# A change to a kernel

A Trainium2 kernel in Tile for eight cores. Each change is traced through the code before it is run; then its result is given, and at the end why.

## The inputs

From the reference program:

~~~python
kernel_name = 'mk_macaron_d1_jaxref_r8_60652c'
_drawn_inputs = setup_float32
def setup_float32(seed: int=0):
    np.random.seed(seed)
    _w = jnp.asarray
    def _L0_attn_setup():
        import jax, jax.numpy as jnp
        import numpy as np
        B, S, D = (4, 256, 128)
        key = jax.random.key(0)
        k1, k2, k3, k4 = jax.random.split(key, 4)
        x = jax.random.normal(k1, (B, S, D), dtype=jnp.float32)
        Qw = jax.random.normal(k2, (D, D), dtype=jnp.float32) / 40
        Kw = jax.random.normal(k3, (D, D), dtype=jnp.float32) / 40
        Vw = jax.random.normal(k4, (D, D), dtype=jnp.float32) / 40
        return {'x': x, 'Qw': Qw, 'Kw': Kw, 'Vw': Vw}
    _L0_attn_in = _L0_attn_setup()
    def _L0_ffn_setup():
        import jax, jax.numpy as jnp
        import numpy as np
        B, S, D, H, E = (2, 256, 128, 512, 8)
        key = jax.random.key(0)
        k0, k1, k2, k3 = jax.random.split(key, 4)
        x = jax.random.normal(k0, (B, S, D), dtype=jnp.float32)
        router_w = jax.random.normal(k1, (E, D), dtype=jnp.float32) * 0.02
        w1 = jax.random.normal(k2, (E, D, H), dtype=jnp.float32) * 0.02
        w2 = jax.random.normal(k3, (E, H, D), dtype=jnp.float32) * 0.02
        return {'x': x, 'router_w': router_w, 'w1': w1, 'w2': w2}
    _L0_ffn_in = _L0_ffn_setup()
    _d = {'L0_attn_x': _L0_attn_in['x'], 'L0_attn_Qw': _L0_attn_in['Qw'], 'L0_attn_Kw': _L0_attn_in['Kw'], 'L0_attn_Vw': _L0_attn_in['Vw'], 'L0_ffn_router_w': _L0_ffn_in['router_w'], 'L0_ffn_w1': _L0_ffn_in['w1'], 'L0_ffn_w2': _L0_ffn_in['w2']}
    _x0 = _d['L0_attn_x']
    _d['L0_attn_x'] = jax.random.normal(jax.random.fold_in(jax.random.key(0), 1), (4, 512, 128), dtype=_x0.dtype)
    del _x0
    return _d
def setup_float32(seed=0):
    import zlib
    import numpy as np
    out = dict(_drawn_inputs(seed))
    spreads = {}
    factors = {'L0_attn_Qw': 8.0, 'L0_attn_Kw': 8.0}
    for name, (base, spread) in spreads.items():
        noise = np.random.default_rng([zlib.crc32(name.encode()), seed]).standard_normal(out[name].shape)
        drawn = base * np.exp(spread * noise) if base else spread * noise
        out[name] = jnp.asarray(drawn.astype(out[name].dtype))
    for name, factor in factors.items():
        out[name] = (out[name] * factor).astype(out[name].dtype)
    return out
def setup_inputs():
    return {k: jnp.asarray(v).astype(jnp.bfloat16) for k, v in setup_float32(0).items()}
~~~

## The kernel

This version passes the check below.

~~~python
import contextlib
import concourse.bass as bass
import concourse.tile as tile
from concourse import mybir
from concourse.libnrt import PhysicalAddress, get_dma_mask_from_physical, logical_to_physical_core_id
BF = mybir.dt.bfloat16
F32 = mybir.dt.float32
U32 = mybir.dt.uint32
ALU = mybir.AluOpType
ACTF = mybir.ActivationFunctionType
AX = mybir.AxisListType
ET = mybir.EngineType
NEG = -1.0e30
E_ = 8
STEP = 0.54
def input_shard_spec():
    return {"L0_attn_x": (("core_a", "core_b"), None, None)}
def route(arm, rank):
    log = arm.logical - arm.logical % 8 + rank
    phys = logical_to_physical_core_id(log, arm.node_id_4)
    dst = PhysicalAddress.from_phys(phys, node_id=arm.node_id_4)
    return dict(pid=dst.pnc, routing_id=dst.rid,
                dma_engine_mask=get_dma_mask_from_physical(int(arm) % 128, phys))
def kernel(tc, ins, outs):
    nc = tc.nc
    out = outs[0]
    x, qw, kw, vw = (ins[k] for k in ("L0_attn_x", "L0_attn_Qw", "L0_attn_Kw", "L0_attn_Vw"))
    rw, w1, w2 = (ins[k] for k in ("L0_ffn_router_w", "L0_ffn_w1", "L0_ffn_w2"))
    with contextlib.ExitStack() as st:
        const = st.enter_context(tc.tile_pool(name="const", bufs=1))
        work = st.enter_context(tc.tile_pool(name="work", bufs=2))
        hpool = st.enter_context(tc.tile_pool(name="hpool", bufs=4))
        ph = st.enter_context(tc.tile_pool(name="ph", bufs=3, space=bass.MemoryType.PSUM))
        py = st.enter_context(tc.tile_pool(name="py", bufs=2, space=bass.MemoryType.PSUM))
        pt = st.enter_context(tc.tile_pool(name="pt", bufs=3, space=bass.MemoryType.PSUM))
        def ct(shape, dt, name):
            return const.tile(shape, dt, name=name)
        xt = ct([128, 2, 2, 128], BF, "xt")
        rwt = ct([8, 128], BF, "rwt")
        qkv = ct([128, 3, 128], BF, "qkv")
        w1t = [ct([128, 512], BF, f"w1_{e}") for e in range(E_)]
        w2t = [ct([128, 4, 128], BF, f"w2_{e}") for e in range(E_)]
        ident = ct([128, 128], BF, "ident")
        mhalf = ct([128, 2], F32, "mhalf")
        iot = ct([128, 8], F32, "iot")
        ones = ct([128, 128], BF, "ones")
        mk = ct([128, 2, 128], BF, "mk")
        mkT = ct([128, 2, 128], BF, "mkT")
        pm = ct([128, 2, 128], BF, "pm")
        V = ct([128, 4, 129], BF, "V")
        rwT = ct([128, 8], BF, "rwT")
        Mt = ct([128, 128], BF, "Mt")
        qkT = ct([128, 2, 128], BF, "qkT")
        x1 = ct([128, 2, 128], F32, "x1")
        x2 = ct([128, 2, 128], F32, "x2")
        xT1 = ct([128, 2, 128], BF, "xT1")
        xT3 = ct([128, 2, 128], BF, "xT3")
        qT = ct([128, 2, 128], BF, "qT")
        own = [ct([128, 128], BF, f"own{t}") for t in range(2)]
        prr = [ct([128, 128], BF, f"prr{t}") for t in range(2)]
        allo = [ct([128, 8, 128], BF, f"allo{t}") for t in range(2)]
        wu = ct([128, 1], F32, "wu")
        for t in range(2):
            nc.vector.memset(allo[t][:], 0.0)
        with tc.collective(replica_groups=[list(range(8))],
                           shared_outs=[prr[0][:], prr[1][:], allo[0][:], allo[1][:]], sems=4) as cc, \
                tc.manual_schedule(engines={ET.PE, ET.Activation, ET.DVE, ET.Pool, ET.SP}):
            nc.sync.dma_start(out=xt[:].rearrange("p t h d -> p t (h d)"),
                              in_=x[:, :, :].rearrange("b (t p h) d -> p (b t) (h d)", t=2, h=2))
            nc.scalar.dma_start(out=w1t[0][:], in_=w1[0, :, :])
            nc.scalar.dma_start(out=rwt[:], in_=rw[:, :])
            nc.sync.dma_start(out=w2t[0][:], in_=w2[0, :, :].rearrange("(p c) d -> p c d", c=4))
            for e in range(1, E_):
                nc.sync.dma_start(out=w1t[e][:], in_=w1[e, :, :])
                nc.sync.dma_start(out=w2t[e][:], in_=w2[e, :, :].rearrange("(p c) d -> p c d", c=4))
                if e == 5:
                    for i, w in enumerate((qw, kw, vw)):
                        nc.sync.dma_start(out=qkv[:, i, :], in_=w[:, :])
            vpid = nc.vector.partition_id()
            hv = nc.vector.snap(vpid % 2)
            nc.gpsimd.memset(ident[:], 0.0)
            nc.gpsimd.memset(mhalf[:], -0.5)
            nc.gpsimd.affine_select(out=ident[:], in_=ident[:], compare_op=ALU.not_equal, fill=1.0, base=0,
                                    pattern=[[-1, 128]], channel_multiplier=1)
            nc.gpsimd.iota(out=iot[:], pattern=[[1, 8]], base=0, channel_multiplier=0,
                           allow_small_or_imprecise_dtypes=True)
            nc.scalar.activation(out=wu[:], in_=mhalf[:, 0:1], func=ACTF.Gelu)
            def late_consts():
                nc.gpsimd.memset(ones[:], 1.0)
                nc.gpsimd.memset(V[:, :, 128:129], 1.0)
                for m, s in ((mk, 1), (mkT, -1)):
                    nc.gpsimd.memset(m[:], 0.0)
                    for i in range(2):
                        nc.gpsimd.affine_select(out=m[:, i, :], in_=m[:, i, :], compare_op=ALU.is_ge, fill=NEG,
                                                base=i - 1, pattern=[[-s, 128]], channel_multiplier=s)
            def rw_transpose():
                rps = pt.tile([128, 8], BF, name="rps", tag="pt")
                nc.tensor.transpose(rps[:], rwt[:], ident[:8, :8])
                nc.vector.tensor_copy(out=rwT[:], in_=rps[:])
            events = []
            def at(t, fn):
                events.append((t, len(events), fn))
            def ln(T, src, dst, after=None):
                c = {}
                def a():
                    c["mv"] = work.tile([128, 2], F32, name="mv")
                    c["rstd"] = work.tile([128, 1], F32, name="rstd")
                    bs = work.tile([128, 6], F32, name="bs")
                    nc.vector.bn_stats(out=bs[:], in_=src)
                    nc.vector.bn_aggr(out=c["mv"][:], in_=bs[:])
                    nc.vector.tensor_scalar(out=c["rstd"][:], in0=c["mv"][:, 1:2], scalar1=1e-5, scalar2=None,
                                            op0=ALU.add)
                def b():
                    nc.gpsimd.tensor_tensor(out=c["rstd"][:], in0=c["rstd"][:], in1=mhalf[:, 0:1], op=ALU.pow)
                def d():
                    c["xn"] = work.tile([128, 128], BF, name="xn")
                    nc.vector.tensor_scalar(out=c["xn"][:], in0=src, scalar1=c["mv"][:, 0:1], scalar2=c["rstd"][:],
                                            op0=ALU.subtract, op1=ALU.mult)
                def e():
                    c["tp"] = pt.tile([128, 128], BF, name="tp", tag="pt")
                    nc.tensor.transpose(c["tp"][:], c["xn"][:], ident[:])
                def f():
                    nc.vector.tensor_copy(out=dst, in_=c["tp"][:])
                at(T, a)
                at(T + 0.45, b)
                at(T + 1.05, d)
                at(T + 1.35, e)
                at(T + 1.5, f)
                return T + 1.75
            def router(T, xT, cw):
                c = {}
                def mm():
                    c["lp"] = pt.tile([128, 8], F32, name="lp", tag="pt")
                    nc.tensor.matmul(c["lp"][:], lhsT=xT, rhs=rwT[:], start=True, stop=True)
                def top():
                    for n, sh, dt in (("mx", 8, F32), ("ix", 8, U32), ("ixf", 2, F32), ("lg", 8, F32), ("th", 8, F32),
                                      ("ps", 8, F32), ("z", 1, F32), ("s", 1, F32), ("ck", 2, F32)):
                        c[n] = work.tile([128, sh], dt, name=n)
                    c["oh"] = work.tile([128, 2, 8], F32, name="oh")
                    nc.vector.tensor_copy(out=c["lg"][:], in_=c["lp"][:])
                    nc.vector.max(out=c["mx"][:], in_=c["lg"][:])
                    nc.vector.tensor_scalar(out=c["th"][:], in0=c["mx"][:], scalar1=c["mx"][:, 0:1], scalar2=None,
                                            op0=ALU.subtract)
                def tanh():
                    nc.scalar.activation(out=c["th"][:], in_=c["th"][:], func=ACTF.Tanh, scale=0.5)
                def idx():
                    nc.vector.max_index(out=c["ix"][:], in_max=c["mx"][:], in_values=c["lg"][:])
                    nc.vector.tensor_copy(out=c["ixf"][:], in_=c["ix"][:, 0:2])
                def fin():
                    th, ps, z, s, ck, oh = (c[n] for n in ("th", "ps", "z", "s", "ck", "oh"))
                    nc.vector.tensor_scalar(out=ps[:], in0=th[:], scalar1=-1.0, scalar2=1.0, op0=ALU.mult, op1=ALU.add)
                    nc.vector.reciprocal(out=ps[:], in_=ps[:])
                    nc.vector.scalar_tensor_tensor(out=ps[:], in0=th[:], scalar=1.0, in1=ps[:], op0=ALU.add,
                                                   op1=ALU.mult)
                    nc.vector.tensor_reduce(out=z[:], in_=ps[:], axis=AX.X, op=ALU.add)
                    nc.vector.tensor_tensor(out=s[:], in0=ps[:, 0:1], in1=ps[:, 1:2], op=ALU.add)
                    nc.vector.scalar_tensor_tensor(out=s[:], in0=z[:], scalar=1e-9, in1=s[:], op0=ALU.mult,
                                                   op1=ALU.add)
                    nc.vector.reciprocal(out=s[:], in_=s[:])
                    nc.vector.tensor_scalar(out=ck[:], in0=ps[:, 0:2], scalar1=s[:], scalar2=0.5, op0=ALU.mult,
                                            op1=ALU.mult)
                    for k in range(2):
                        nc.vector.tensor_scalar(out=oh[:, k, :], in0=iot[:], scalar1=c["ixf"][:, k:k + 1],
                                                scalar2=ck[:, k:k + 1], op0=ALU.is_equal, op1=ALU.mult)
                    nc.vector.tensor_tensor(out=cw[:], in0=oh[:, 0, :], in1=oh[:, 1, :], op=ALU.add)
                at(T, mm)
                at(T + 0.15, top)
                at(T + 0.6, tanh)
                at(T + 0.65, idx)
                at(T + 1.0, fin)
                return T + 2.6
            class Piece:
                def __init__(self, src, xT, cw, res):
                    self.src, self.xT, self.cw, self.res = src, xT, cw, res
                    self.acc, self.y, self.hT = src, None, {}
                def head(self, e):
                    h = ph.tile([128, 4, 128], F32, name="h", tag="ph")
                    for c in range(4):
                        nc.tensor.matmul(h[:, c, :], lhsT=w1t[e][:].rearrange("d (m c) -> d c m", c=4)[:, c, :],
                                         rhs=self.xT, start=True, stop=True)
                    hT = hpool.tile([128, 4, 128], BF, name="hT")
                    nc.scalar.activation(out=hT[:], in_=h[:], func=ACTF.Gelu)
                    self.hT[e] = hT
                def tail(self, e):
                    if e % 2 == 0:
                        self.y = py.tile([128, 2, 128], F32, name="y", tag="py")
                    hT = self.hT.pop(e)
                    y = self.y
                    for c in range(4):
                        nc.tensor.matmul(y[:, e % 2, :], lhsT=hT[:, c, :], rhs=w2t[e][:, c, :],
                                         start=(c == 0), stop=(c == 3))
                    if e % 2:
                        for k in (e - 1, e):
                            if k == E_ - 1:
                                nacc = self.res
                            else:
                                nt = work.tile([128, 128], F32, name="acc", tag="acc", bufs=4)
                                nacc = nt[:]
                            nc.vector.scalar_tensor_tensor(out=nacc, in0=y[:, k % 2, :], scalar=self.cw[:, k:k + 1],
                                                           in1=self.acc, op0=ALU.mult, op1=ALU.add)
                            self.acc = nacc
            def ffn(T, steps, step=STEP, lag=2):
                end = {}
                for i, (p, e) in enumerate(steps):
                    at(T + i * step, lambda p=p, e=e: p.head(e))
                    at(T + (i + lag) * step + 0.01, lambda p=p, e=e: p.tail(e))
                    end[p] = T + (i + lag) * step + 1.0
                return end
            def exchange(t):
                for arm in tc.SwitchCoreId([ET.Pool], n=256):
                    r = route(arm, (arm.logical % 8) ^ 1)
                    cc.remote_dma(prr[t][:], own[t][:], remote_sem=cc.sems[t], **r)
                    cc.wait_inc(cc.sems[t], bin(r["dma_engine_mask"]).count("1"), acquire=[prr[t][:]])
            def gather(t):
                for arm in tc.SwitchCoreId([ET.Pool], n=256):
                    rank = arm.logical % 8
                    if rank:
                        cc.remote_dma(allo[t][:, rank, :], allo[t][:, 0, :], remote_sem=cc.sems[2 + t],
                                      **route(arm, 0))
                    else:
                        n = 0
                        for r in range(1, 8):
                            src = logical_to_physical_core_id(arm.logical + r, arm.node_id_4)
                            n += bin(get_dma_mask_from_physical(src, int(arm) % 128)).count("1")
                        cc.wait_inc(cc.sems[2 + t], n, acquire=[allo[t][:]])
                ov = out[:, :, :].rearrange("b (t p h) d -> t p b (h d)", t=2, h=2)[t]
                nc.sync.dma_start(out=ov, in_=allo[t][:].rearrange("p (b h) d -> p b (h d)", h=2))
            def build_M():
                qps = pt.tile([128, 2, 128], BF, name="qps", tag="pt")
                for i in range(2):
                    nc.tensor.transpose(qps[:, i, :], qkv[:, i, :], ident[:])
                nc.vector.tensor_copy(out=qkT[:], in_=qps[:])
                mps = pt.tile([128, 128], F32, name="mps", tag="pt")
                nc.tensor.matmul(mps[:], lhsT=qkT[:, 0, :], rhs=qkT[:, 1, :], start=True, stop=True)
                nc.vector.tensor_scalar(out=Mt[:], in0=mps[:], scalar1=float(128 ** -0.5), scalar2=None, op0=ALU.mult)
            def peer_masks():
                nc.vector.tensor_copy(out=pm[:, 0, :], in_=mk[:, bass.ds(hv, 1), :])
                nc.vector.tensor_copy(out=pm[:, 1, :], in_=mkT[:, bass.ds(hv, 1), :])
            def attn(T, t, xfer):
                c = {}
                ks = [(own[0], mk[:, 1, :], mkT[:, 1, :]), (prr[0], pm[:, 0, :], pm[:, 1, :])]
                if t:
                    ks = [(own[0], None, None), (prr[0], None, None)] + \
                         [(own[1], mk[:, 1, :], mkT[:, 1, :]), (prr[1], pm[:, 0, :], pm[:, 1, :])]
                n = len(ks)
                q = qT[:, t, :]
                def scores(i):
                    key, m, _ = ks[i]
                    nc.tensor.matmul(c["S"][:, i, :], lhsT=q, rhs=key[:], start=True, stop=m is None)
                    if m is not None:
                        nc.tensor.matmul(c["S"][:, i, :], lhsT=ident[:], rhs=m, start=False, stop=True)
                def scoresT(i):
                    key, _, mT = ks[i]
                    nc.tensor.matmul(c["ST"][:, i, :], lhsT=key[:], rhs=q, start=(i == 0), stop=False)
                    if mT is not None:
                        nc.tensor.matmul(c["ST"][:, i, :], lhsT=ident[:], rhs=mT, start=False, stop=False)
                def value(i):
                    c["v"] = pt.tile([128, 128], F32, name="vp", tag="pt")
                    nc.tensor.matmul(c["v"][:], lhsT=ks[i][0][:], rhs=qkv[:, 2, :], start=True, stop=True)
                    nc.vector.tensor_copy(out=V[:, i, 0:128], in_=c["v"][:])
                def p1():
                    c["q"] = pt.tile([128, 128], F32, name="qp", tag="pt")
                    nc.tensor.matmul(c["q"][:], lhsT=Mt[:], rhs=own[t][:], start=True, stop=True)
                    nc.vector.tensor_copy(out=q, in_=c["q"][:])
                    value(n - 2)
                def p2():
                    c["S"] = pt.tile([128, n, 128], F32, name="S", tag="pt")
                    c["ST"] = pt.tile([128, n, 128], F32, name="ST", tag="pt")
                    for i in range(n - 1):
                        scores(i)
                        scoresT(i)
                def p3():
                    scores(n - 1)
                    scoresT(n - 1)
                    nm = work.tile([128, 1], F32, name="nm")
                    dg = work.tile([128, 128], BF, name="dg")
                    nc.vector.tensor_reduce(out=nm[:], in_=c["S"][:].rearrange("p a b -> p (a b)"), axis=AX.X,
                                            op=ALU.max, negate=True)
                    nc.vector.tensor_scalar(out=dg[:], in0=ident[:], scalar1=nm[:], scalar2=None, op0=ALU.mult)
                    c["dg"] = dg
                    value(n - 1)
                def p4():
                    nc.tensor.matmul(c["ST"][:], lhsT=ones[:],
                                     rhs=c["dg"][:].unsqueeze(1).to_broadcast([128, n, 128]), start=False, stop=True)
                    c["PT"] = work.tile([128, n, 128], BF, name=f"PT{t}")
                    nc.scalar.activation(out=c["PT"][:], in_=c["ST"][:], func=ACTF.Exp)
                def p5():
                    o = pt.tile([128, 129], F32, name="o", tag="pt")
                    for i in range(n):
                        nc.tensor.matmul(o[:], lhsT=c["PT"][:, i, :], rhs=V[:, i, :], start=(i == 0),
                                         stop=(i == n - 1))
                    rl = work.tile([128, 1], F32, name="rl")
                    nc.vector.reciprocal(out=rl[:], in_=o[:, 128:129])
                    nc.vector.scalar_tensor_tensor(out=x2[:, t, :], in0=o[:, 0:128], scalar=rl[:], in1=x1[:, t, :],
                                                   op0=ALU.mult, op1=ALU.add)
                at(T, lambda: exchange(t))
                at(T + 0.05, p1)
                at(T + 0.4, p2)
                at(T + xfer, p3)
                at(T + xfer + 0.95 + 0.3 * t, p4)
                at(T + xfer + 1.5 + 0.5 * t, p5)
                return T + xfer + 2.2 + 0.5 * t
            def chain(T, t, cw):
                T = ln(T, x1[:, t, :], own[t][:])
                T = attn(T, t, 1.4)
                T = ln(T, x2[:, t, :], xT3[:, t, :])
                router(T + 0.02, xT3[:, t, :], cw)
                return T
            cw1 = [ct([128, 8], F32, f"cw1_{t}") for t in range(2)]
            cw3 = [ct([128, 8], F32, f"cw3_{t}") for t in range(2)]
            xsrc = [xt[:, t, bass.ds(hv, 1), :].rearrange("p a d -> p (a d)") for t in range(2)]
            A1 = Piece(xsrc[0], xT1[:, 0, :], cw1[0], x1[:, 0, :])
            B1 = Piece(xsrc[1], xT1[:, 1, :], cw1[1], x1[:, 1, :])
            A2 = Piece(x2[:, 0, :], xT3[:, 0, :], cw3[0], allo[0][:, 0, :])
            B2 = Piece(x2[:, 1, :], xT3[:, 1, :], cw3[1], allo[1][:, 0, :])
            T0 = 2.3
            at(0.0, rw_transpose)
            Ta = ln(T0, xsrc[0], xT1[:, 0, :])
            router(Ta + 0.02, xT1[:, 0, :], cw1[0])
            Tb = ln(T0 + 0.6, xsrc[1], xT1[:, 1, :])
            at(Ta, late_consts)
            router(Ta + 2.4, xT1[:, 1, :], cw1[1])
            at(Ta + 2.9, peer_masks)
            s1 = [(A1, 0), (A1, 1), (B1, 0), (A1, 2), (A1, 3), (B1, 1), (A1, 4), (A1, 5), (B1, 2), (A1, 6), (A1, 7)] + \
                 [(B1, e) for e in range(3, 8)]
            end = ffn(Ta + 0.05, s1)
            at(Ta + 10 * STEP, build_M)
            Ta = chain(end[A1], 0, cw3[0])
            Tb = chain(end[B1], 1, cw3[1])
            end = ffn(Ta, [(A2, e) for e in range(8)] + [(B2, e) for e in range(8)])
            at(end[A2], lambda: gather(0))
            at(end[B2], lambda: gather(1))
            for _, _, fn in sorted(events, key=lambda v: v[:2]):
                fn()
~~~

## The check

Each version is built for the chip and then run in the instruction-level simulator with its race detector on. The run must end, and the outputs must be finite and agree with the reference within bounds. A version can fail by a data race, a semaphore race, a deadlock, NaN or inf, wrong values, a read of memory that it has not written, or a refusal by the build. The simulator fills memory that was never written with NaN and refuses most reads of bytes that still belong to an earlier tile. Tile gives a tile its slot at its first write; tiles of one tag take their slots in the order in which the code first writes them, while other ready work may be reordered; a deadlock over slots is found when the kernel is built.

## Change 1, to the kernel above

~~~diff
--- before.py
+++ after.py
@@ -12,7 +12,8 @@
 ET = mybir.EngineType
 NEG = -1.0e30
 E_ = 8
-STEP = 0.54
+STEP = 0.5
+GROUPS = ((0, 2), (2, 4), (4, 6), (6, 7), (7, 8))
 def input_shard_spec():
     return {"L0_attn_x": (("core_a", "core_b"), None, None)}
 def route(arm, rank):
@@ -31,8 +32,7 @@
         work = st.enter_context(tc.tile_pool(name="work", bufs=2))
         hpool = st.enter_context(tc.tile_pool(name="hpool", bufs=4))
         ph = st.enter_context(tc.tile_pool(name="ph", bufs=3, space=bass.MemoryType.PSUM))
-        py = st.enter_context(tc.tile_pool(name="py", bufs=2, space=bass.MemoryType.PSUM))
-        pt = st.enter_context(tc.tile_pool(name="pt", bufs=3, space=bass.MemoryType.PSUM))
+        pt = st.enter_context(tc.tile_pool(name="pt", bufs=5, space=bass.MemoryType.PSUM))
         def ct(shape, dt, name):
             return const.tile(shape, dt, name=name)
         xt = ct([128, 2, 2, 128], BF, "xt")
@@ -73,9 +73,8 @@
             for e in range(1, E_):
                 nc.sync.dma_start(out=w1t[e][:], in_=w1[e, :, :])
                 nc.sync.dma_start(out=w2t[e][:], in_=w2[e, :, :].rearrange("(p c) d -> p c d", c=4))
-                if e == 5:
-                    for i, w in enumerate((qw, kw, vw)):
-                        nc.sync.dma_start(out=qkv[:, i, :], in_=w[:, :])
+            for i, w in enumerate((qw, kw, vw)):
+                nc.sync.dma_start(out=qkv[:, i, :], in_=w[:, :])
             vpid = nc.vector.partition_id()
             hv = nc.vector.snap(vpid % 2)
             nc.gpsimd.memset(ident[:], 0.0)
@@ -85,6 +84,10 @@
             nc.gpsimd.iota(out=iot[:], pattern=[[1, 8]], base=0, channel_multiplier=0,
                            allow_small_or_imprecise_dtypes=True)
             nc.scalar.activation(out=wu[:], in_=mhalf[:, 0:1], func=ACTF.Gelu)
+            def router_consts():
+                for i in range(2):
+                    nc.gpsimd.memset(rr[i][:, 8:9], -4.0)
+                    nc.gpsimd.memset(uu[i][:, 0:1], 0.5)
             def late_consts():
                 nc.gpsimd.memset(ones[:], 1.0)
                 nc.gpsimd.memset(V[:, :, 128:129], 1.0)
@@ -122,52 +125,71 @@
                 def f():
                     nc.vector.tensor_copy(out=dst, in_=c["tp"][:])
                 at(T, a)
-                at(T + 0.45, b)
-                at(T + 1.05, d)
-                at(T + 1.35, e)
-                at(T + 1.5, f)
-                return T + 1.75
-            def router(T, xT, cw):
-                c = {}
-                def mm():
+                at(T + 0.7, b)
+                at(T + 1.3, d)
+                at(T + 1.7, e)
+                at(T + 1.9, f)
+                return T + 2.2
+            rr = [ct([128, 9], F32, f"rr{i}") for i in range(2)]
+            uu = [ct([128, 2], F32, f"uu{i}") for i in range(2)]
+            def router(T, pieces):
+                cs = [dict(xT=xT, cw=cw, r=rr[i], u=uu[i]) for i, (xT, cw) in enumerate(pieces)]
+                def each(fn):
+                    def run():
+                        for c in cs:
+                            fn(c)
+                    return run
+                def mm(c):
                     c["lp"] = pt.tile([128, 8], F32, name="lp", tag="pt")
-                    nc.tensor.matmul(c["lp"][:], lhsT=xT, rhs=rwT[:], start=True, stop=True)
-                def top():
-                    for n, sh, dt in (("mx", 8, F32), ("ix", 8, U32), ("ixf", 2, F32), ("lg", 8, F32), ("th", 8, F32),
-                                      ("ps", 8, F32), ("z", 1, F32), ("s", 1, F32), ("ck", 2, F32)):
+                    nc.tensor.matmul(c["lp"][:], lhsT=c["xT"], rhs=rwT[:], start=True, stop=True)
+                    for n, sh, dt in (("mx", 8, F32), ("nb", 1, F32), ("ix", 8, U32), ("ixf", 2, F32), ("th", 8, F32),
+                                      ("z", 1, F32), ("s", 1, F32), ("ck", 2, F32)):
                         c[n] = work.tile([128, sh], dt, name=n)
-                    c["oh"] = work.tile([128, 2, 8], F32, name="oh")
-                    nc.vector.tensor_copy(out=c["lg"][:], in_=c["lp"][:])
-                    nc.vector.max(out=c["mx"][:], in_=c["lg"][:])
-                    nc.vector.tensor_scalar(out=c["th"][:], in0=c["mx"][:], scalar1=c["mx"][:, 0:1], scalar2=None,
-                                            op0=ALU.subtract)
-                def tanh():
-                    nc.scalar.activation(out=c["th"][:], in_=c["th"][:], func=ACTF.Tanh, scale=0.5)
-                def idx():
-                    nc.vector.max_index(out=c["ix"][:], in_max=c["mx"][:], in_values=c["lg"][:])
-                    nc.vector.tensor_copy(out=c["ixf"][:], in_=c["ix"][:, 0:2])
-                def fin():
-                    th, ps, z, s, ck, oh = (c[n] for n in ("th", "ps", "z", "s", "ck", "oh"))
-                    nc.vector.tensor_scalar(out=ps[:], in0=th[:], scalar1=-1.0, scalar2=1.0, op0=ALU.mult, op1=ALU.add)
-                    nc.vector.reciprocal(out=ps[:], in_=ps[:])
-                    nc.vector.scalar_tensor_tensor(out=ps[:], in0=th[:], scalar=1.0, in1=ps[:], op0=ALU.add,
-                                                   op1=ALU.mult)
-                    nc.vector.tensor_reduce(out=z[:], in_=ps[:], axis=AX.X, op=ALU.add)
-                    nc.vector.tensor_tensor(out=s[:], in0=ps[:, 0:1], in1=ps[:, 1:2], op=ALU.add)
-                    nc.vector.scalar_tensor_tensor(out=s[:], in0=z[:], scalar=1e-9, in1=s[:], op0=ALU.mult,
-                                                   op1=ALU.add)
-                    nc.vector.reciprocal(out=s[:], in_=s[:])
-                    nc.vector.tensor_scalar(out=ck[:], in0=ps[:, 0:2], scalar1=s[:], scalar2=0.5, op0=ALU.mult,
-                                            op1=ALU.mult)
-                    for k in range(2):
-                        nc.vector.tensor_scalar(out=oh[:, k, :], in0=iot[:], scalar1=c["ixf"][:, k:k + 1],
-                                                scalar2=ck[:, k:k + 1], op0=ALU.is_equal, op1=ALU.mult)
-                    nc.vector.tensor_tensor(out=cw[:], in0=oh[:, 0, :], in1=oh[:, 1, :], op=ALU.add)
-                at(T, mm)
-                at(T + 0.15, top)
-                at(T + 0.6, tanh)
-                at(T + 0.65, idx)
-                at(T + 1.0, fin)
+                    c["eq"] = work.tile([128, 2, 8], F32, name="eq")
+                def tanh(c):
+                    nc.scalar.activation(out=c["th"][:], in_=c["mx"][:], func=ACTF.Tanh, bias=c["nb"][:], scale=0.5)
+                def eq(c, k):
+                    nc.vector.tensor_scalar(out=c["eq"][:, k, :], in0=iot[:], scalar1=c["ixf"][:, k:k + 1],
+                                            scalar2=None, op0=ALU.is_equal)
+                def div(c):
+                    nc.vector.tensor_scalar(out=c["r"][:, 0:8], in0=c["th"][:], scalar1=-1.0, scalar2=1.0,
+                                            op0=ALU.mult, op1=ALU.add)
+                def div2(c):
+                    nc.vector.reciprocal(out=c["r"][:, 0:8], in_=c["r"][:, 0:8])
+                def zsum(c):
+                    nc.vector.tensor_reduce(out=c["z"][:], in_=c["r"][:], axis=AX.X, op=ALU.add)
+                def u(c):
+                    nc.vector.tensor_scalar(out=c["u"][:, 1:2], in0=c["r"][:, 1:2], scalar1=-0.5, scalar2=None,
+                                            op0=ALU.add)
+                def ssum(c):
+                    nc.vector.scalar_tensor_tensor(out=c["s"][:], in0=c["z"][:], scalar=1e-9, in1=c["r"][:, 1:2],
+                                                   op0=ALU.mult, op1=ALU.add)
+                stages = [
+                    (0.0, mm),
+                    (0.2, lambda c: nc.vector.max(out=c["mx"][:], in_=c["lp"][:])),
+                    (0.4, lambda c: nc.vector.tensor_scalar(out=c["nb"][:], in0=c["mx"][:, 0:1], scalar1=-0.5,
+                                                            scalar2=None, op0=ALU.mult)),
+                    (0.6, tanh),
+                    (0.5, lambda c: nc.vector.max_index(out=c["ix"][:], in_max=c["mx"][:], in_values=c["lp"][:])),
+                    (0.7, lambda c: nc.vector.tensor_copy(out=c["ixf"][:], in_=c["ix"][:, 0:2])),
+                    (0.9, lambda c: eq(c, 0)),
+                    (0.95, lambda c: eq(c, 1)),
+                    (1.0, div),
+                    (1.2, div2),
+                    (1.4, zsum),
+                    (1.5, u),
+                    (1.6, ssum),
+                    (1.8, lambda c: nc.vector.reciprocal(out=c["s"][:], in_=c["s"][:])),
+                    (2.0, lambda c: nc.vector.tensor_scalar(out=c["ck"][:], in0=c["u"][:], scalar1=c["s"][:],
+                                                            scalar2=0.5, op0=ALU.mult, op1=ALU.mult)),
+                    (2.2, lambda c: nc.vector.tensor_scalar(out=c["cw"][:], in0=c["eq"][:, 0, :],
+                                                            scalar1=c["ck"][:, 0:1], scalar2=None, op0=ALU.mult)),
+                    (2.4, lambda c: nc.vector.scalar_tensor_tensor(out=c["cw"][:], in0=c["eq"][:, 1, :],
+                                                                   scalar=c["ck"][:, 1:2], in1=c["cw"][:],
+                                                                   op0=ALU.mult, op1=ALU.add)),
+                ]
+                for dt_, fn in stages:
+                    at(T + dt_, each(fn))
                 return T + 2.6
             class Piece:
                 def __init__(self, src, xT, cw, res):
@@ -182,21 +204,22 @@
                     nc.scalar.activation(out=hT[:], in_=h[:], func=ACTF.Gelu)
                     self.hT[e] = hT
                 def tail(self, e):
-                    if e % 2 == 0:
-                        self.y = py.tile([128, 2, 128], F32, name="y", tag="py")
+                    lo, hi = next(g for g in GROUPS if g[0] <= e < g[1])
+                    if e == lo:
+                        self.y = pt.tile([128, hi - lo, 128], F32, name="y", tag="pt")
                     hT = self.hT.pop(e)
                     y = self.y
                     for c in range(4):
-                        nc.tensor.matmul(y[:, e % 2, :], lhsT=hT[:, c, :], rhs=w2t[e][:, c, :],
+                        nc.tensor.matmul(y[:, e - lo, :], lhsT=hT[:, c, :], rhs=w2t[e][:, c, :],
                                          start=(c == 0), stop=(c == 3))
-                    if e % 2:
-                        for k in (e - 1, e):
+                    if e == hi - 1:
+                        for k in range(lo, hi):
                             if k == E_ - 1:
                                 nacc = self.res
                             else:
                                 nt = work.tile([128, 128], F32, name="acc", tag="acc", bufs=4)
                                 nacc = nt[:]
-                            nc.vector.scalar_tensor_tensor(out=nacc, in0=y[:, k % 2, :], scalar=self.cw[:, k:k + 1],
+                            nc.vector.scalar_tensor_tensor(out=nacc, in0=y[:, k - lo, :], scalar=self.cw[:, k:k + 1],
                                                            in1=self.acc, op0=ALU.mult, op1=ALU.add)
                             self.acc = nacc
             def ffn(T, steps, step=STEP, lag=2):
@@ -204,7 +227,7 @@
                 for i, (p, e) in enumerate(steps):
                     at(T + i * step, lambda p=p, e=e: p.head(e))
                     at(T + (i + lag) * step + 0.01, lambda p=p, e=e: p.tail(e))
-                    end[p] = T + (i + lag) * step + 1.0
+                    end[p] = T + (i + lag) * step + 0.02
                 return end
             def exchange(t):
                 for arm in tc.SwitchCoreId([ET.Pool], n=256):
@@ -304,7 +327,7 @@
                 T = ln(T, x1[:, t, :], own[t][:])
                 T = attn(T, t, 1.4)
                 T = ln(T, x2[:, t, :], xT3[:, t, :])
-                router(T + 0.02, xT3[:, t, :], cw)
+                router(T + 0.02, [(xT3[:, t, :], cw)])
                 return T
             cw1 = [ct([128, 8], F32, f"cw1_{t}") for t in range(2)]
             cw3 = [ct([128, 8], F32, f"cw3_{t}") for t in range(2)]
@@ -313,18 +336,24 @@
             B1 = Piece(xsrc[1], xT1[:, 1, :], cw1[1], x1[:, 1, :])
             A2 = Piece(x2[:, 0, :], xT3[:, 0, :], cw3[0], allo[0][:, 0, :])
             B2 = Piece(x2[:, 1, :], xT3[:, 1, :], cw3[1], allo[1][:, 0, :])
-            T0 = 2.3
-            at(0.0, rw_transpose)
+            def dummies(n):
+                d = ph.tile([128, 4, 128], F32, name="d", tag="ph")
+                for i in range(n):
+                    nc.tensor.matmul(d[:, i % 4, :], lhsT=ident[:], rhs=ident[:], start=True, stop=True)
+            T0 = 2.4
+            for i in range(9):
+                at(0.5 + 0.4 * i, lambda: dummies(4))
             Ta = ln(T0, xsrc[0], xT1[:, 0, :])
-            router(Ta + 0.02, xT1[:, 0, :], cw1[0])
             Tb = ln(T0 + 0.6, xsrc[1], xT1[:, 1, :])
+            at(Ta - 0.3, rw_transpose)
+            at(0.0, router_consts)
             at(Ta, late_consts)
-            router(Ta + 2.4, xT1[:, 1, :], cw1[1])
-            at(Ta + 2.9, peer_masks)
-            s1 = [(A1, 0), (A1, 1), (B1, 0), (A1, 2), (A1, 3), (B1, 1), (A1, 4), (A1, 5), (B1, 2), (A1, 6), (A1, 7)] + \
-                 [(B1, e) for e in range(3, 8)]
+            router(Ta + 0.02, [(xT1[:, 0, :], cw1[0]), (xT1[:, 1, :], cw1[1])])
+            at(Ta + 5, peer_masks)
+            s1 = [(A1, 0), (A1, 1), (A1, 2), (A1, 3), (B1, 0), (A1, 4), (B1, 1), (A1, 5), (A1, 6), (A1, 7)] + \
+                 [(B1, e) for e in range(2, 8)]
             end = ffn(Ta + 0.05, s1)
-            at(Ta + 10 * STEP, build_M)
+            at(Ta + 12.5 * STEP, build_M)
             Ta = chain(end[A1], 0, cw3[0])
             Tb = chain(end[B1], 1, cw3[1])
             end = ffn(Ta, [(A2, e) for e in range(8)] + [(B2, e) for e in range(8)])
~~~

### Trace

1. The hunks in order.
 - Constants: `STEP` goes from 0.54 to 0.5, and `GROUPS` is new.
 - Pools: `py` is removed and `pt` goes from 3 to 5 slots.
 - The `qkv` loads move behind the expert weight loads.
 - `router_consts` writes columns of the new tiles `rr` and `uu`.
 - `ln` event offsets grow; it returns T+2.2.
 - `router` is rewritten into 17 timed stages over a list of pieces. New work tags are `nb` and `eq`; `lg`, `ps` and `oh` go.
 - `tail` groups experts by `GROUPS`; `y` moves to tag `pt`.
 - `end[p]` is now 0.02 after the last tail, where it was 1.0 after the last tail's nominal slot.
 - `chain` calls the new router.
 - The driver adds `dummies` on tag `ph`, uses one router call for A1 and B1, reorders `s1`, and moves `rw_transpose`, `peer_masks` and `build_M`.

2. Banks. `h`, `d` and a four-block `S` or `ST` are 4*128*4 = 2048 bytes, one bank each. `ph` 3 plus `pt` 5 is 8 banks, the PSUM size the Trainium skill gives. The widest group is 2, so `y` is at most 1024 bytes. The new SBUF tiles are tens of bytes per partition. Space closes.

3. Algebra of the router. `th` = tanh(0.5*mx - 0.5*mx0), by `bias=c["nb"][:], scale=0.5`. With r = 1/(1-th), the exponential is p = 2r-1. The nine-column sum gives sum(r)-4 = sum(p)/2. Since p0 = 1, (p0+p1)/2 = r1, so `s` is half the old sum. `u` is (0.5, r1-0.5), half of p. The quotient and the final 0.5 agree with the old `ck`. The values would be right.

4. Operands. `max` and `max_index` read `lp` directly from PSUM; each has one PSUM tensor input, and `mx` is in SBUF. That meets the one-PSUM-input limit for VectorE. `router_consts` only writes SBUF from GpSimd, and is emitted at 0.0, before `div` and `zsum`. Closed.

5. Emission order. The last lines sort `events` by time and then by insertion, and call each function. So the numbers decide which access the code writes first, and a dependency of a read can only be on a write already emitted. `T0` = 2.4. The first `ln` returns `Ta` = 4.6: its `e` is at 4.1 and `f` at 4.3. The second starts at 3.0: `a` 3.0, `b` 3.7, `d` 4.3, `e` 4.7, `f` 4.9. `rw_transpose` is at 4.3, so `rwT` precedes the router.

6. Router 1 has T = 4.62. `each(mm)` runs both pieces at T + 0.0. For piece 0, `xT1[:, 0, :]` was written at 4.3. For piece 1, is `xT1[:, 1, :]` written before 4.62? Its only writer is `f` of the second `ln`, `nc.vector.tensor_copy(out=dst, in_=c["tp"][:])`, at 4.9. Even its transpose is at 4.7. So `nc.tensor.matmul(c["lp"][:], lhsT=c["xT"], rhs=rwT[:], ...)` for piece 1 is emitted ahead of the write and has nothing to wait for; the later copy is instead held behind this read. The bytes were never written. This is a fault on every schedule that respects the code's order.

7. The gate `cw1[0]`. Its two writes are at T+2.2 = 6.82 and T+2.4 = 7.02. Where is its first read? `ffn` starts at 4.65; A1's expert 1 is i = 1, so its tail is at 4.65 + 3*0.5 + 0.01 = 6.16. GROUPS (0, 2) gives hi - 1 = 1, so that tail executes the combine with `scalar=self.cw[:, k:k + 1]` for k = 0 and 1. Read 6.16 is before write 6.82. Nothing else writes `cw1[0]`, so this is a read of a wholly unwritten tile. In the passing code `fin` came at Ta + 1.02 and the tail at Ta + 1.68, so there the order was right.

8. Same test on the others. B1's group (0, 2) closes at i = 6: 4.65 + 4.01 = 8.66, after 7.02; `cw1[1]` is ordered, though its contents come from step 6.
 For the second layer: `end[A1]` = 4.65 + 5.5 + 0.02 = 10.17. Chain A: `ln` to 12.37, `attn` to 15.97, `ln` to 18.17. Router T = 18.19, so `cw3[0]` is first written at 20.39. A2's expert 1 tail is at 18.17 + 1.51 = 19.68, again earlier.
 `end[B1]` = 13.17, and chain B ends at 21.67. `cw3[1]` is written from 23.89; B2's expert 1 (i = 9) tail is at 18.17 + 5.51 = 23.68, again earlier.

9. Does a slot cycle come before these in the build? During stage 1, `pt` holds at most two open `y` tiles (B1's from 7.66 to 8.66, A1's from 8.16 to 9.16). Both `lp` tiles are last read by `max_index` at 5.12, ahead of the first `y` at 5.66. In attention `S` and `ST` are held together with one `y` and one short tile: four of five. `dummies` tiles have no reader and free after their matmuls. Router work tags have two slots and two pieces. No cycle shows.

10. Remaining moves. `build_M` at 4.6 + 6.25 = 10.85 precedes `p1` at 12.42. `peer_masks` at 9.6 precedes `p3` at 13.77. `late_consts` at 4.6 precedes the value and mask reads. `ident` is set up before any event, so the dummies read written bytes. The exchange and gather counts are untouched.

11. Weighing. Four reads are emitted ahead of their writers: `xT1[:, 1, :]` at 4.62, and `cw1[0]`, `cw3[0]`, `cw3[1]` at their first combines. The first is met earliest and all are certain. The memory holds the NaN fill; the root is reading unwritten memory. The forecast is a failure by an unwritten read.

Verdict before the run: it reads memory that it has not written, or goes out of bounds (chance of passing: 3 in 100).

### Result

The version read memory that it had not written, or went out of bounds.

~~~text
concourse.bass_interp.WorkerFailure: Worker process crashed during simulation: 1 (exit code 1), 2 (exit code 1), 3 (exit code 1), 4 (exit code 1), 5 (exit code 1), 6 (exit code 1), 7 (exit code 1), 8 (exit code 1)
Worker 1 raised RuntimeError: Attempt to read data for sbuf tensor xT1_141 (id: 38) accessed memory that's uninitialized
(The other workers' errors are in this exception's `raised`, and on stderr.)
~~~

## Trying a fix

Step 6 found it: the uninitialized tensor `xT1_141` that worker 1 names is `xT1`, whose piece 1 half is read at 4.62 and written at 4.9. The repair orders this read, and also the gate reads of steps 7 and 8, behind their writers.

~~~diff
--- before.py
+++ after.py
@@ -349,13 +349,13 @@
             at(0.0, router_consts)
             at(Ta, late_consts)
-            router(Ta + 0.02, [(xT1[:, 0, :], cw1[0]), (xT1[:, 1, :], cw1[1])])
+            router(Tb + 0.02, [(xT1[:, 0, :], cw1[0]), (xT1[:, 1, :], cw1[1])])
             at(Ta + 5, peer_masks)
             s1 = [(A1, 0), (A1, 1), (A1, 2), (A1, 3), (B1, 0), (A1, 4), (B1, 1), (A1, 5), (A1, 6), (A1, 7)] + \
                  [(B1, e) for e in range(2, 8)]
-            end = ffn(Ta + 0.05, s1)
+            end = ffn(Tb + 1.0, s1)
             at(Ta + 12.5 * STEP, build_M)
             Ta = chain(end[A1], 0, cw3[0])
             Tb = chain(end[B1], 1, cw3[1])
-            end = ffn(Ta, [(A2, e) for e in range(8)] + [(B2, e) for e in range(8)])
+            end = ffn(Ta + 1.0, [(A2, e) for e in range(8)] + [(B2, e) for e in range(8)])
             at(end[A2], lambda: gather(0))
             at(end[B2], lambda: gather(1))
~~~

The joint router starts at 5.22, after 4.9, and finishes both gates at 7.62; the first combine is at 7.71. Later, `cw3[0]` is complete at 22.14 against 22.23, and `cw3[1]` at 25.64 against 26.23. `build_M` at 10.85 still precedes `p1` at 13.97. Bank and `hT` counts do not grow. The remaining risk is a value fault in the new router that the first fault hid. A pass is likely. Chance of passing: 87 in 100.

The patched version passed the check.

The pass confirms that the patched order reads no unwritten byte in the simulator; it was not run on a chip. It cures the fault with more order than needed. In `ffn` only the combines read the gates, yet A1's first head moves from 4.65 to 6.2 and A2's also waits longer. No run tested one hunk alone, and the combines clear the gates by 0.09 at the tightest.

## Why change 1 failed

The calls run in the order of the sort by time, and a read can wait only for a write already emitted. The order comes from the code's sort, and the error from the refusal of unwritten bytes.

A chip would be harmed (not run): the instruction order gives the matmul whatever the SBUF held, so the gates of the second piece would be wrong.

Before the change, `router(Ta + 2.4, xT1[:, 1, :], cw1[1])` came well after the copy at Ta + 0.35.

The trace in hindsight. The forecast was right. Step 6 decided it.

Step 1 is false in "`end[p]` is now 0.02 after the last tail": the tail is at (i + lag) * step + 0.01, so the gap is 0.01. No verdict hangs on it.

The second faults of steps 7 and 8 recount correctly, but the failing run stopped before it could show them. The one patch puts all four reads behind their writers, so its pass does not show that the gate reads would have failed alone.

The failing run reached simulation, which settles step 9's slot doubt for its build, and the pass settles it for the patched order. The patched version keeps the algebra of step 3, and its outputs agreed with the reference within bounds.

To carry over. When a change batches two pieces' work at one emission time, or moves timed events in a kernel that emits by sorted time, compute for each read whether its writer is emitted earlier, piece by piece and including the small gate tiles.
